# A change to a kernel

A Trainium2 kernel in raw Bass. Each change is traced through the code before it is run; then its result is given, and at the end why.

## The inputs

From the reference program:

~~~python
kernel_name = 'mk_hybrid_d1_jaxref_r4_1c4de5'
~~~

The reference program's inputs, by name, type and shape:

~~~text
L0_attn_a_x: float32 [1, 2048, 512]
L0_attn_a_w_project: float32 [1536, 512]
L0_attn_a_w_out: float32 [512, 512]
L0_attn_b_time_decay: float32 [512]
L0_attn_b_time_first: float32 [512]
L0_attn_b_time_mix_k: float32 [1, 1, 512]
L0_attn_b_time_mix_v: float32 [1, 1, 512]
L0_attn_b_time_mix_r: float32 [1, 1, 512]
L0_attn_b_key_w: float32 [512, 512]
L0_attn_b_value_w: float32 [512, 512]
L0_attn_b_receptance_w: float32 [512, 512]
L0_attn_b_output_w: float32 [512, 512]
L0_ffn_gate_w: float32 [512, 32]
L0_ffn_w_gate: float32 [32, 512, 352]
L0_ffn_w_up: float32 [32, 512, 352]
L0_ffn_w_down: float32 [32, 352, 512]
L0_ffn_sw_gate: float32 [512, 704]
L0_ffn_sw_up: float32 [512, 704]
L0_ffn_sw_down: float32 [704, 512]
~~~

## The kernel

This version passes the check below. Parts that the changes do not touch are left out, as marked.

~~~python
from contextlib import ExitStack
import numpy as np
import concourse.bass as bass
from concourse import mybir
F32 = mybir.dt.float32
F32R = mybir.dt.float32r
BF16 = mybir.dt.bfloat16
I32 = mybir.dt.int32
U32 = mybir.dt.uint32
ALU = mybir.AluOpType
ACT = mybir.ActivationFunctionType
AX = mybir.AxisListType
P = 128
T = 2048
D = 512
KD = D // P
# ... lines 17 to 27 left out
        self.eng, self.sem, self.n = eng, sem, 0
    def step(self, instruction):
        instruction.then_inc(self.sem, 1)
        self.n += 1
    def wait(self):
        self.eng.wait_ge(self.sem, self.n)
    def link(self, instruction):
        self.step(instruction)
        self.wait()
# ... lines 37 to 39 left out
    def sem(self, name):
        self.sems.append(self.nc.alloc_semaphore(name=name))
        return self.sems[-1]
# ... lines 43 to 93 left out
        def sb(name, shape, dt=F32):
            return s.enter_context(nc.sbuf_tensor(name, shape, dt))
# ... lines 96 to 100 left out
        hi = sb("a_hi", [P, NS, BW], F32R)
        lo = sb("a_lo", [P, NS, BW], F32R)
        norm = Norm(k, "a_norm", s)
        p_turn = s.enter_context(nc.psum_tensor("a_p_turn", [P, 2, BW], F32))
# ... lines 105 to 111 left out
        turned = k.sem("a_turned")
# ... lines 113 to 216 left out
def stage_attention(k, ident, values, qk_hi, qk_lo, shift_rows, heads_out):
# ... lines 218 to 237 left out
    with ExitStack() as s:
        def sb(name, shape, dt=F32):
            return s.enter_context(nc.sbuf_tensor(name, shape, dt))
# ... lines 241 to 253 left out
        shift = sb("b_shift", [P, 2, NT])
# ... lines 255 to 260 left out
        p_turn = s.enter_context(nc.psum_tensor("b_p_turn", [P, BW], F32))
# ... lines 262 to 265 left out
        loaded = [k.sem(f"b_stack_loaded{i}") for i in range(2)]
# ... lines 267 to 269 left out
        rows_ready = k.sem("b_rows_ready")
# ... lines 271 to 284 left out
        LOADED = 6 * 16
# ... lines 286 to 493 left out
def stage_attn_out(k, x, wo, ident, heads, resid):
    nc = k.nc
    with ExitStack() as s:
        def sb(name, shape, dt=F32):
            return s.enter_context(nc.sbuf_tensor(name, shape, dt))
        w = sb("c_w", [P, KD, D])
        heads_t = sb("c_heads_t", [P, 2, KD, P])
        p_turn = s.enter_context(nc.psum_tensor("c_p_turn", [P, 2, KD, P], F32))
        p_mm = s.enter_context(nc.psum_tensor("c_p_mm", [P, 2, D], F32))
        x_loaded, w_loaded = k.sem("c_x_loaded"), k.sem("c_w_loaded")
        turned, turned_copied = k.sem("c_turned"), k.sem("c_turned_copied")
        product, added = k.sem("c_product"), k.sem("c_added")
        with nc.Block() as block:
# ... lines 507 to 524 left out
            def _(pe):
# ... lines 526 to 533 left out
                for t in range(NT):
# ... lines 535 to 537 left out
                    if t >= 2:
                        pe.wait_ge(added, t - 1)
# ... lines 540 to 542 left out
E = 32
TOPK = 6
# ... lines 545 to 547 left out
M = 352
SM = 2 * M
FULL = SM // P
# ... lines 551 to 574 stand in the diff
    nc = k.nc
    with ExitStack() as s:
        def sb(what, shape, dt=F32):
            return s.enter_context(nc.sbuf_tensor(f"{name}_{what}", shape, dt))
# ... lines 579 to 585 left out
        NG = 2
        act_gate = sb("act_gate", [P, NG, BW])
        up = sb("up", [P, NG, BW])
        hidden = sb("hidden", [P, 2, FULL + 1, BW])
        down = sb("down", [P, 2, D])
# ... lines 591 to 602 left out
        weight = sb("weight", [P, NT, TOPK])
        chosen = sb("chosen", [P, TOPK, NT, E])
        taken = sb("taken", [P, NT, E])
# ... lines 606 to 612 stand in the diff
        zeros_b = sb("zeros_b", [P, P], BF16)
        base = sb("base", [P, NT, E])
        total = sb("total", [P, E])
        tiles_i = sb("tiles_i", [P, E], I32)
        tiles_f = sb("tiles_f", [P, E])
        ones_e = sb("ones_e", [P, E])
        end = sb("end", [P, E])
        place = sb("place", [P, NT, E])
# ... lines 621 to 624 left out
        tile_of = sb("tile_of", [P, TOPK, NT])
        row_of = sb("row_of", [P, TOPK, NT])
        NR = 3
        row_hot = sb("row_hot", [P, NR, P])
        tile_hot = sb("tile_hot", [P, NR, 2, TILES])
# ... lines 630 to 639 stand in the diff
        p_count = s.enter_context(nc.psum_tensor(f"{name}_p_count", [P, NT, E], F32))
        p_table = s.enter_context(nc.psum_tensor(f"{name}_p_table", [P, 2 * TILES], F32))
        turn_banks = [p_down[:], p_count[:].rearrange("p t e -> p (t e)")]
        def sem(what):
            return k.sem(f"{name}_{what}")
        w_loaded, gate_loaded = sem("w_loaded"), sem("gate_loaded")
        consts, pool_steps, steps = sem("consts"), sem("pool_steps"), sem("vector_steps")
        normed, turned, xT_ready = sem("normed"), sem("turned"), sem("xT_ready")
# ... lines 648 to 654 stand in the diff
        xn_stored, spare_stored = [sem(f"xn_stored{i}") for i in range(2)], sem("spare_stored")
        NF = FULL + 1
# ... lines 657 to 659 left out
        with nc.Block() as block:
            @block.sync
            def _(sp):
                sp.dma_start(wg[:], gate_w).then_inc(gate_loaded, 16)
                sp.dma_start(wup[:], shared_up).then_inc(w_loaded, 16)
                sp.dma_start(wdown[:, 0:FULL, :], shared_down[0:FULL * P, :].rearrange("(c p) d -> p c d", p=P)).then_inc(w_loaded, 16)
                sp.dma_start(wdown[0:TAIL, FULL, :], shared_down[FULL * P:SM, :]).then_inc(w_loaded, 16)
# ... lines 667 to 681 left out
            def _(pool):
# ... lines 683 to 685 left out
                pool.memset(zero_row[:], 0.0).then_inc(consts, 1)
                pool.memset(ones_e[:], 1.0).then_inc(consts, 1)
                pool.memset(base[:, 0, :], 0.0).then_inc(consts, 1)
# ... lines 689 to 695 stand in the diff
                pool.affine_select(out=before_b[:], in_=zeros_b[:], compare_op=ALU.is_ge, fill=1.0, base=0,
                                   pattern=[[-1, P]], channel_multiplier=1).then_inc(consts, 1)
                for b in range(NB):
                    for f in range(NF):
# ... lines 700 to 705 left out
                        pool.tensor_tensor(hidden[0:z, b % 2, f, :], act_gate[0:z, n % NG, :], up[0:z, n % NG, :], ALU.mult).then_inc(hidden_ready, 1)
# ... lines 707 to 739 left out
            def _(v):
# ... lines 741 to 792 left out
                v.tensor_copy(place[:], p_count[:]).then_inc(before_read, 1)
                v.wait_ge(total_ready, 1)
                for t in range(1, NT):
                    chain.link(v.tensor_tensor(base[:, t, :], base[:, t - 1, :], p_count[:, t - 1, :], ALU.add))
                chain.link(v.tensor_tensor(total[:], base[:, NT - 1, :], p_count[:, NT - 1, :], ALU.add))
# ... lines 798 to 803 stand in the diff
                chain.link(v.tensor_tensor(place[:], place[:], base[:], ALU.add))
                chain.link(v.tensor_tensor(place[:], place[:], total[:].unsqueeze(1).to_broadcast([P, NT, E]), ALU.add))
# ... lines 806 to 812 left out
                for n, (kk, t) in enumerate(hots):
                    r = n % NR
# ... lines 815 to 822 stand in the diff
                chain.step(v.memset(disp.row_weights[:, TILES:], 0.0))
                chain.link(v.tensor_scalar(unfilled[:], table[:, 0, :], 0.0, spare1[:], ALU.is_equal, ALU.mult))
# ... lines 825 to 849 stand in the diff
                    n = b * NF + f
                    z = size_of(f)
# ... lines 852 to 898 left out
                count = p_count[:].rearrange("p t e -> p (t e)")
                pe.matmul(count, before_b[:], taken_b[:], start=True, stop=True).then_inc(before_ready, 1)
                pe.wait_ge(before_read, 1)
                pe.matmul(count, ones_b[:], taken_b[:], start=True, stop=True).then_inc(total_ready, 1)
                shared_block(1)
                tables(0, len(hots) // 2)
# ... lines 905 to 931 stand in the diff
        p_hid = s.enter_context(nc.psum_tensor(f"{name}_p_hid", [P, MC, P], F32))
# ... lines 933 to 1135 stand in the diff
    K_, V_, R_ = range(3)
    with ExitStack() as s:
        def sb(what, shape, dt=F32):
            return s.enter_context(nc.sbuf_tensor(f"r_{what}", shape, dt))
# ... lines 1140 to 1161 left out
        p_turn = s.enter_context(nc.psum_tensor("r_p_turn", [P, 2, BW], F32))
        p_mm = s.enter_context(nc.psum_tensor("r_p_mm", [P, 4, BW], F32))
        p_out = s.enter_context(nc.psum_tensor("r_p_out", [P, 2, D], F32))
        def sem(what):
            return k.sem(f"r_{what}")
        x_loaded, vec_loaded, w_loaded, wo_loaded = sem("x_loaded"), sem("vec_loaded"), sem("w_loaded"), sem("wo_loaded")
        steps, w_exp, normed, turned, xT_ready = sem("vector_steps"), sem("w_exp"), sem("normed"), sem("turned"), sem("xT_ready")
        scaled, mixed_ready, product, copied = sem("scaled"), sem("mixed_ready"), sem("product"), sem("copied")
        pp_ready, keep_exponent, peak_ready = sem("pp_ready"), sem("keep_exponent"), sem("peak_ready")
        take_exponent, e1_exponent, e2_exponent, ev_ready, weights_ready, e_ready = sem("take_exponent"), sem("e1_exponent"), sem("e2_exponent"), sem("ev_ready"), sem("weights_ready"), sem("e_ready")
        scans_done, fraction_ready, y_ready, pool_steps = sem("scans_done"), sem("fraction_ready"), sem("y_ready"), sem("pool_steps")
# ... lines 1173 to 1411 left out
def on_partitions(w):
    return np.ascontiguousarray(w.reshape(-1, P, w.shape[-1]).transpose(1, 0, 2))
def lay_ffn(inputs):
# ... lines 1415 to 1428 stand in the diff
         ("time_decay", "time_first", "time_mix_k", "time_mix_v", "time_mix_r", "key_w", "value_w", "receptance_w", "output_w")}
    column = lambda v: v.reshape(KD, P).T
    return {
        "mixes": np.ascontiguousarray(np.stack([column(a["time_mix_" + n]) for n in "kvr"], 1)),
        "decay": np.ascontiguousarray(column(a["time_decay"])),
        "first": np.ascontiguousarray(column(a["time_first"])),
# ... lines 1435 to 1443 stand in the diff
        k = Kernel(nc)
        qk_hi, qk_lo = k.dram("qk_hi", [2 * D, T]), k.dram("qk_lo", [2 * D, T])
        shift_rows = k.dram("shift_rows", [2, T])
        ident = ctx.enter_context(nc.sbuf_tensor("ident", [P, P], F32))[:]
        def layer(n, fill):
            xn_rows, acc_rows = k.dram(f"xn_rows{n}", [ROWS, D]), k.dram(f"acc_rows{n}", [ROWS, D])
            with ExitStack() as s:
                disp = Dispatch(k, s, f"disp{n}")
                with ExitStack() as r:
                    resid = r.enter_context(nc.sbuf_tensor(f"resid{n}", [P, NT, D], F32))
# ... lines 1454 to 1460 stand in the diff
            with ExitStack() as s:
                values = s.enter_context(nc.sbuf_tensor("values", [P, NT, D], F32))
# ... lines 1463 to 1474 left out
        def load(resid):
            with nc.Block() as block:
                @block.sync
                def _(sp):
                    sp.dma_start(resid[:], rows(time_mixed)).then_inc(resid_loaded, 16)
                    sp.wait_ge(resid_loaded, 16)
# ... lines 1481 to 1487 left out
def kernel(**inputs):
    import concourse.bacc as bacc
    from concourse.bass_utils import run_bass_kernel_spmd
    ffn, rwkv = lay_ffn(inputs), lay_rwkv(inputs)
    x = np.ascontiguousarray(np.asarray(inputs["L0_attn_a_x"]))
    laid_out = {
        "x": x,
# ... lines 1495 to 1501 stand in the diff
    nc = bacc.Bacc("TRN2", target_bir_lowering=False, num_devices=1)
    arrays, args = {}, []
# ... lines 1504 to 1510 left out
~~~

## The check

Each version is built for the chip and then run in the instruction-level simulator with its race detector on. The run must end, and the outputs must be finite and agree with the reference within bounds. A version can fail by a data race, a semaphore race, a deadlock, NaN or inf, wrong values, a read of memory that it has not written, or a refusal by the build. The simulator fills memory that was never written with NaN and refuses most reads of bytes that still belong to an earlier tile.

## Change 1, to the kernel above

~~~diff
--- before.py
+++ after.py
@@ -551,24 +551,29 @@
 TAIL = SM - FULL * P
 MC = -(-M // P)
 MTAIL = M - (MC - 1) * P
-MAX_TILES = (T * TOPK - E) // P + E
-TILES = P
+MIN_TILES = 2
+MAX_TILES = T * TOPK // P + MIN_TILES * E
+TILES = MAX_TILES
 PER_TURN = 6
 MAX_TURNS = -(-(MAX_TILES - 2) // PER_TURN)
-COLUMNS = 2 + MAX_TURNS * PER_TURN + 3
-assert MAX_TILES <= TILES
+AHEAD = 5
+COLUMNS = 2 + MAX_TURNS * PER_TURN + AHEAD + 1
 ROWS = T + P
 UP = KD * 2 * M
 WORDS = UP + MC * D
-SLOTS = 3
+PIECE = WORDS // 2
+RAW = 2
+SPLIT = 3
 class Dispatch:
     def __init__(self, k, scope, name):
         def sb(what, shape, dt):
             return scope.enter_context(k.nc.sbuf_tensor(f"{name}_{what}", shape, dt))
         self.row_ids = sb("row_ids", [P, COLUMNS], I32)
         self.row_weights = sb("row_weights", [P, COLUMNS], F32)
-        self.tile_expert = sb("tile_expert", [1, COLUMNS], I32)
-        self.tile_slot = sb("tile_slot", [1, COLUMNS], I32)
+        self.weights_at = sb("weights_at", [1, COLUMNS], I32)
+        self.piece_from = sb("piece_from", [1, COLUMNS], I32)
+        self.piece_to = sb("piece_to", [1, COLUMNS], I32)
+        self.piece_expert = sb("piece_expert", [1, COLUMNS], I32)
         self.n_turns = sb("n_turns", [1, 1], I32)
         self.release = sb("release", [1, E], I32)
 def stage_router(k, name, ident, resid, gate_w, shared_up, shared_down, xn_rows, acc_rows, disp):
@@ -606,7 +611,7 @@
         taken_b = sb("taken_b", [P, NT * E], BF16)
         iota_e = sb("iota_e", [P, E])
         iota_p = sb("iota_p", [P, P])
-        own_p = sb("own_p", [P, 1])
+        iota_t = sb("iota_t", [P, COLUMNS])
         token1 = sb("token1", [P, NT])
         before_b = sb("before_b", [P, P], BF16)
         ones_b = sb("ones_b", [P, P], BF16)
@@ -630,10 +635,11 @@
         table = sb("table", [P, 2, TILES])
         unfilled = sb("unfilled", [P, TILES])
         spare1 = sb("spare1", [P, 1])
-        ended = sb("ended", [P, E])
-        of_tile = sb("of_tile", [P, 3])
-        third_i = sb("third_i", [P, 1], I32)
-        third_f = sb("third_f", [P, 1])
+        expert_of = sb("expert_of", [1, COLUMNS])
+        begin_of = sb("begin_of", [1, COLUMNS])
+        piece_of = sb("piece_of", [1, COLUMNS])
+        quotient_i = sb("quotient_i", [1, COLUMNS], I32)
+        quotient = sb("quotient", [1, COLUMNS])
         p_mm = s.enter_context(nc.psum_tensor(f"{name}_p_mm", [P, 4, BW], F32))
         p_down = s.enter_context(nc.psum_tensor(f"{name}_p_down", [P, D], F32))
         p_logits = s.enter_context(nc.psum_tensor(f"{name}_p_logits", [P, NT, E], F32))
@@ -648,7 +654,6 @@
         logits_ready, top_ready, exp_ready = sem("logits_ready"), sem("top_ready"), sem("exp_ready")
         taken_ready, before_ready, before_read, total_ready = sem("taken_ready"), sem("before_ready"), sem("before_read"), sem("total_ready")
         hot_ready, hot_used = sem("hot_ready"), sem("hot_used")
-        column_ready, row_ready = sem("column_ready"), sem("row_ready")
         product, gate_act, up_copied, hidden_ready = sem("product"), sem("gate_act"), sem("up_copied"), sem("hidden_ready")
         down_ready, down_copied, acc_ready = sem("down_ready"), sem("down_copied"), sem("acc_ready")
         acc_stored = [sem(f"acc_stored{i}") for i in range(2)]
@@ -689,7 +694,7 @@
                 pool.memset(beaten[:], 0.0).then_inc(consts, 1)
                 pool.iota(iota_e[:], [[1, E]], base=0, channel_multiplier=0, allow_small_or_imprecise_dtypes=True).then_inc(consts, 1)
                 pool.iota(iota_p[:], [[1, P]], base=0, channel_multiplier=0, allow_small_or_imprecise_dtypes=True).then_inc(consts, 1)
-                pool.iota(own_p[:], [[1, 1]], base=0, channel_multiplier=1, allow_small_or_imprecise_dtypes=True).then_inc(consts, 1)
+                pool.iota(iota_t[:], [[1, COLUMNS]], base=0, channel_multiplier=0, allow_small_or_imprecise_dtypes=True).then_inc(consts, 1)
                 pool.iota(spare1[:], [[1, 1]], base=T + 1, channel_multiplier=1, allow_small_or_imprecise_dtypes=True).then_inc(consts, 1)
                 pool.iota(token1[:], [[P, NT]], base=1, channel_multiplier=1, allow_small_or_imprecise_dtypes=True).then_inc(consts, 1)
                 pool.memset(rank[:], 0.0).then_inc(consts, 1)
@@ -798,6 +803,7 @@
                 chain.link(v.tensor_scalar(tiles_i[:], total[:], float(P - 1), None, ALU.add))
                 chain.link(v.tensor_scalar(tiles_i[:], tiles_i[:], 7, None, ALU.arith_shift_right))
                 chain.link(v.tensor_copy(tiles_f[:], tiles_i[:]))
+                chain.link(v.tensor_scalar(tiles_f[:], tiles_f[:], float(MIN_TILES), None, ALU.max))
                 chain.link(v.tensor_tensor_scan(end[:], ones_e[:], tiles_f[:], 0.0, ALU.mult, ALU.add))
                 chain.link(v.tensor_tensor(total[:], end[:], tiles_f[:], ALU.subtract))
                 chain.link(v.tensor_scalar(total[:], total[:], float(P), None, ALU.mult))
@@ -815,8 +821,8 @@
                     if n >= NR:
                         v.wait_ge(hot_used, n - NR + 1)
                     v.tensor_scalar(row_hot[:, r, :], iota_p[:], row_of[:, kk, t:t + 1], None, ALU.is_equal).then_inc(hot_ready, 1)
-                    v.tensor_scalar(tile_hot[:, r, 0, :], iota_p[:], tile_of[:, kk, t:t + 1], token1[:, t:t + 1], ALU.is_equal, ALU.mult).then_inc(hot_ready, 1)
-                    v.tensor_scalar(tile_hot[:, r, 1, :], iota_p[:], tile_of[:, kk, t:t + 1], weight[:, t, kk:kk + 1], ALU.is_equal, ALU.mult).then_inc(hot_ready, 1)
+                    v.tensor_scalar(tile_hot[:, r, 0, :], iota_t[:, 0:TILES], tile_of[:, kk, t:t + 1], token1[:, t:t + 1], ALU.is_equal, ALU.mult).then_inc(hot_ready, 1)
+                    v.tensor_scalar(tile_hot[:, r, 1, :], iota_t[:, 0:TILES], tile_of[:, kk, t:t + 1], weight[:, t, kk:kk + 1], ALU.is_equal, ALU.mult).then_inc(hot_ready, 1)
                 v.wait_ge(hot_used, len(hots))
                 chain.link(v.tensor_copy(table[:].rearrange("p a t -> p (a t)"), p_table[:]))
                 chain.step(v.tensor_copy(disp.row_weights[:, 0:TILES], table[:, 1, :]))
@@ -825,25 +831,43 @@
                 chain.link(v.tensor_tensor(unfilled[:], unfilled[:], table[:, 0, :], ALU.add))
                 chain.step(v.tensor_scalar(disp.row_ids[:, TILES:], spare1[:].to_broadcast([P, COLUMNS - TILES]), -1.0, None, ALU.add))
                 chain.step(v.tensor_scalar(disp.row_ids[:, 0:TILES], unfilled[:], -1.0, None, ALU.add))
-                chain.link(v.tensor_scalar(ended[:], end[:], own_p[:], None, ALU.is_le))
-                chain.link(v.tensor_reduce(of_tile[:, 0:1], ended[:], AX.X, ALU.add))
-                chain.link(v.tensor_scalar(of_tile[:, 0:1], of_tile[:, 0:1], float(E - 1), None, ALU.min))
-                chain.link(v.tensor_scalar(third_i[:], of_tile[:, 0:1], 171.0, None, ALU.mult))
-                chain.link(v.tensor_scalar(third_i[:], third_i[:], 9, None, ALU.arith_shift_right))
-                chain.link(v.tensor_copy(third_f[:], third_i[:]))
-                chain.link(v.scalar_tensor_tensor(of_tile[:, 1:2], third_f[:], -float(SLOTS), of_tile[:, 0:1], ALU.mult, ALU.add))
-                v.tensor_scalar(of_tile[:, 1:2], of_tile[:, 1:2], float(WORDS), None, ALU.mult).then_inc(column_ready, 1)
-                v.wait_ge(row_ready, 1)
-                chain.step(v.tensor_copy(disp.tile_expert[:, 0:TILES], p_table[0:1, 0:TILES]))
-                chain.step(v.tensor_copy(disp.tile_slot[:, 0:TILES], p_table[0:1, TILES:2 * TILES]))
-                chain.step(v.memset(disp.tile_expert[:, TILES:], 0))
-                chain.step(v.memset(disp.tile_slot[:, TILES:], 0))
-                chain.step(v.memset(disp.release[:], 1))
-                chain.wait()
+                compared = chosen[0:1].rearrange("p k t e -> p (k t e)")
+                HALF = -(-COLUMNS // 2)
+                for first in (0, HALF):
+                    n = min(HALF, COLUMNS - first)
+                    ended = compared[:, 0:n * E].rearrange("p (t e) -> p t e", e=E)
+                    ends = end[0:1].unsqueeze(1).to_broadcast([1, n, E])
+                    chain.link(v.tensor_tensor(ended, ends, iota_t[0:1, first:first + n].unsqueeze(2).to_broadcast([1, n, E]), ALU.is_le))
+                    chain.link(v.tensor_reduce(expert_of[:, first:first + n], ended, AX.X, ALU.add))
+                    chain.link(v.tensor_tensor(ended, ended, ends, ALU.mult))
+                    chain.link(v.tensor_reduce(begin_of[:, first:first + n], ended, AX.X, ALU.max))
+                def multiple_of(out, of, modulus, by, add):
+                    scaled, shift = (171.0, 9) if modulus == 3 else (1.0, 1)
+                    chain.link(v.tensor_scalar(quotient_i[:], of, scaled, None, ALU.mult))
+                    chain.link(v.tensor_scalar(quotient_i[:], quotient_i[:], shift, None, ALU.arith_shift_right))
+                    chain.link(v.tensor_copy(quotient[:], quotient_i[:]))
+                    chain.link(v.scalar_tensor_tensor(quotient[:], quotient[:], -float(modulus), of, ALU.mult, ALU.add))
+                    chain.link(v.scalar_tensor_tensor(out[:, 0:COLUMNS - 1], quotient[:, 1:COLUMNS], float(by), add[:, 1:COLUMNS], ALU.mult, ALU.add))
+                chain.link(v.tensor_scalar(expert_of[:], expert_of[:], float(E - 1), None, ALU.min))
+                chain.link(v.tensor_scalar(quotient_i[:], expert_of[:], 171.0, None, ALU.mult))
+                chain.link(v.tensor_scalar(quotient_i[:], quotient_i[:], 9, None, ALU.arith_shift_right))
+                chain.link(v.tensor_copy(quotient[:], quotient_i[:]))
+                chain.link(v.scalar_tensor_tensor(quotient[:], quotient[:], -float(SPLIT), expert_of[:], ALU.mult, ALU.add))
+                chain.link(v.tensor_scalar(disp.weights_at[:], quotient[:], float(WORDS), None, ALU.mult))
+                chain.link(v.tensor_tensor(piece_of[:], iota_t[0:1], begin_of[:], ALU.subtract))
+                chain.link(v.tensor_scalar(piece_of[:], piece_of[:], 1.0, float(PIECE), ALU.min, ALU.mult))
+                chain.link(v.tensor_scalar(expert_of[:], expert_of[:], 1.0, None, ALU.add))
+                for table_row in (disp.piece_from, disp.piece_to, disp.piece_expert):
+                    chain.step(v.memset(table_row[:, COLUMNS - 1:], 0))
+                multiple_of(disp.piece_from, expert_of[:], RAW, WORDS, piece_of)
+                multiple_of(disp.piece_to, expert_of[:], SPLIT, WORDS, piece_of)
+                chain.link(v.tensor_scalar(disp.piece_expert[:, 0:COLUMNS - 1], expert_of[:, 1:COLUMNS], float(E - 1), None, ALU.min))
                 assert PER_TURN == 6 and all(n * 171 >> 10 == n // 6 for n in range(TILES + PER_TURN))
+                assert all(n * 171 >> 9 == n // 3 for n in range(E + 1))
                 chain.link(v.tensor_scalar(disp.n_turns[:], end[0:1, E - 1:E], PER_TURN - 3.0, 171.0, ALU.add, ALU.mult))
                 chain.link(v.tensor_scalar(disp.n_turns[:], disp.n_turns[:], 10, None, ALU.arith_shift_right))
-                chain.link(v.tensor_scalar(disp.release[:, SLOTS:E], end[0:1, 0:E - SLOTS], 1.0, None, ALU.add))
+                chain.step(v.memset(disp.release[:, 0:SPLIT], MIN_TILES))
+                chain.link(v.tensor_scalar(disp.release[:, SPLIT:E], end[0:1, 0:E - SPLIT], float(MIN_TILES), None, ALU.add))
             @block.tensor
             def _(pe):
                 def shared_up(b, f):
@@ -905,27 +929,25 @@
                 shared_block(2)
                 tables(len(hots) // 2, len(hots))
                 shared_block(3)
-                pe.wait_ge(column_ready, 1)
-                for i in range(2):
-                    m = pe.matmul(p_table[0:1, i * TILES:(i + 1) * TILES], of_tile[:, i:i + 1], ident, start=True, stop=True)
-                m.then_inc(row_ready, 1)
-def stage_experts(k, name, ident, up_w, down_w, xn_rows, acc_rows, disp):
+def stage_experts(k, name, ident, weights, xn_rows, acc_rows, disp):
     nc = k.nc
     with ExitStack() as s:
         def sb(what, shape, dt=F32):
             return s.enter_context(nc.sbuf_tensor(f"{name}_{what}", shape, dt))
-        ring = sb("ring", [P, SLOTS * WORDS])
-        rows_in = sb("rows_in", [P, 2, D])
-        rows_t = sb("rows_t", [P, 2, KD, P])
+        NROWS, NY = 6, 3
+        raw = sb("raw", [P, RAW * WORDS])
+        hi = sb("hi", [P, SPLIT * WORDS], F32R)
+        lo = sb("lo", [P, SPLIT * WORDS], F32R)
+        rows_in = sb("rows_in", [P, NROWS, D])
+        rows_hi = sb("rows_hi", [P, 2, KD, P], F32R)
+        rows_lo = sb("rows_lo", [P, 2, KD, P], F32R)
         gate = sb("gate", [P, 2, M])
         hidden = sb("hidden", [P, 2, MC * P])
         hidden_hi = sb("hidden_hi", [P, 2, MC, P], F32R)
         hidden_lo = sb("hidden_lo", [P, 2, MC, P], F32R)
-        down_hi = sb("down_hi", [P, 2, MC, D], F32R)
-        down_lo = sb("down_lo", [P, 2, MC, D], F32R)
-        y = sb("y", [P, 2, D])
-        ids_in = sb("ids_in", [P, 2], I32)
-        ids_out = sb("ids_out", [P, 2], I32)
+        y = sb("y", [P, NY, D])
+        ids_in = sb("ids_in", [P, NROWS], I32)
+        ids_out = sb("ids_out", [P, NROWS], I32)
         p_turn = s.enter_context(nc.psum_tensor(f"{name}_p_turn", [P, KD, P], F32))
         p_gate = s.enter_context(nc.psum_tensor(f"{name}_p_gate", [P, 2, BW], F32))
         p_up = s.enter_context(nc.psum_tensor(f"{name}_p_up", [P, 2, BW], F32))
@@ -933,203 +955,235 @@
         p_y = s.enter_context(nc.psum_tensor(f"{name}_p_y", [P, 2, D], F32))
         def sem(what):
             return k.sem(f"{name}_{what}")
-        consts, loaded, gathered, turned, rows_ready = sem("consts"), sem("loaded"), [sem(f"gathered{i}") for i in range(2)], sem("turned"), sem("rows_ready")
-        products_ready, gate_ready, hidden_ready, hidden_turned, hidden_copied = sem("products_ready"), sem("gate_ready"), sem("hidden_ready"), sem("hidden_turned"), sem("hidden_copied")
-        hidden_hi_ready, down_hi_ready, down_lo_ready, down_free = sem("hidden_hi_ready"), sem("down_hi_ready"), sem("down_lo_ready"), sem("down_free")
-        down_order = sem("down_order")
+        consts, loaded = sem("consts"), sem("loaded")
+        gathered = [sem(f"gathered{i}") for i in range(NROWS)]
+        turned, rows_hi_ready, rows_lo_ready = sem("turned"), sem("rows_hi_ready"), sem("rows_lo_ready")
+        split_hi_ready, split_done = sem("split_hi_ready"), sem("split_done")
+        products_ready, gate_ready, hidden_ready, hidden_turned = sem("products_ready"), sem("gate_ready"), sem("hidden_ready"), sem("hidden_turned")
+        hidden_hi_ready, hidden_lo_ready = sem("hidden_hi_ready"), sem("hidden_lo_ready")
         tiles_done, y_ready, y_free, added = sem("tiles_done"), sem("y_ready"), sem("y_free"), sem("added")
         ids_in_ready, ids_out_ready = sem("ids_in_ready"), sem("ids_out_ready")
-        slot_free, gather_order, add_order = sem("slot_free"), sem("gather_order"), sem("add_order")
-        LOADED = 3 * 16
+        raw_free, gather_order, add_order, hi_free = sem("raw_free"), sem("gather_order"), sem("add_order"), sem("hi_free")
+        FIRST_PIECES = 3
         def number(eng, ap, most):
             return eng.value_load(ap, min_val=0, max_val=most)
         def turns(eng):
             return number(eng, disp.n_turns[0:1, 0:1], MAX_TURNS)
-        def down_weights(eng, t):
-            at = number(eng, disp.tile_slot[0:1, bass.ds(t, 1)], (SLOTS - 1) * WORDS) + UP
-            whole = (MC - 1) * D
-            return ring[:, bass.ds(at, whole)].rearrange("p (c d) -> p c d", d=D), ring[0:MTAIL, bass.ds(at + whole, D)]
+        def at_tile(eng, table, t, most):
+            return number(eng, table[0:1, bass.ds(t, 1)], most)
+        def in_turn(r, q):
+            return r * PER_TURN + 2 + q
         with nc.Block() as block:
             @block.sync
             def _(sp):
-                with sp.Fori(0, E) as e:
-                    sp.wait_ge(tiles_done, number(sp, disp.release[0:1, bass.ds(e, 1)], TILES))
-                    sp.sem_inc(slot_free, 1)
-                    at = (e % SLOTS) * WORDS
-                    sp.dma_start(ring[:, bass.ds(at, UP)], up_w[bass.ds(e, 1), :, :].rearrange("e p w -> (e p) w")).then_inc(loaded, 16)
-                    sp.dma_start(ring[:, bass.ds(at + UP, (MC - 1) * D)].rearrange("p (c d) -> p c d", d=D),
-                                 down_w[bass.ds(e, 1), 0:(MC - 1) * P, :].rearrange("e (c p) d -> p (e c) d", p=P)).then_inc(loaded, 16)
-                    sp.dma_start(ring[0:MTAIL, bass.ds(at + UP + (MC - 1) * D, D)],
-                                 down_w[bass.ds(e, 1), (MC - 1) * P:M, :].rearrange("e p d -> (e p) d")).then_inc(loaded, 16)
-                    sp.wait_ge(loaded, (e + 1) * LOADED)
-                    sp.sem_inc(slot_free, 1)
+                def load(e, at):
+                    sp.dma_start(raw[:, bass.ds(at, WORDS)], weights[bass.ds(e, 1), :, :].rearrange("e p w -> (e p) w")).then_inc(loaded, 16)
+                for e in range(RAW):
+                    load(e, e * WORDS)
+                    sp.wait_ge(loaded, (e + 1) * 16)
+                with sp.Fori(RAW, E) as e:
+                    sp.wait_ge(split_done, number(sp, disp.release[0:1, bass.ds(e, 1)], TILES + MIN_TILES))
+                    sp.sem_inc(raw_free, 1)
+                    load(e, (e % RAW) * WORDS)
+                    sp.wait_ge(loaded, (e + 1) * 16)
+                    sp.sem_inc(raw_free, 1)
             @block.gpsimd
             def _(pool):
-                def gather(t, i):
-                    pool.tensor_copy(ids_in[:, i:i + 1], disp.row_ids[:, bass.ds(t, 1)]).then_inc(ids_in_ready, 1)
-                    pool.wait_ge(ids_in_ready, t + 1)
-                    pool.sem_inc(gather_order, 1)
+                def gather(i):
                     pool.indirect_dma_start(out=rows_in[:, i, :], out_offset=None, in_=xn_rows,
                                             in_offset=bass.IndirectOffsetOnAxis(ap=ids_in[:, i:i + 1].bitcast(U32), axis=0)).then_inc(gathered[i], 16)
-                def add(t, i):
-                    if not (isinstance(t, int) and t == 0):
-                        pool.wait_ge(added, t * 16)
-                        pool.sem_inc(y_free, 1)
-                    pool.tensor_copy(ids_out[:, i:i + 1], disp.row_ids[:, bass.ds(t, 1)]).then_inc(ids_out_ready, 1)
-                    pool.wait_ge(ids_out_ready, t + 1)
-                    pool.wait_ge(y_ready, t + 1)
-                    pool.sem_inc(add_order, 1)
-                    pool.indirect_dma_start(out=acc_rows, out_offset=bass.IndirectOffsetOnAxis(ap=ids_out[:, i:i + 1].bitcast(U32), axis=0),
+                def add(i, c):
+                    pool.indirect_dma_start(out=acc_rows, out_offset=bass.IndirectOffsetOnAxis(ap=ids_out[:, c:c + 1].bitcast(U32), axis=0),
                                             in_=y[:, i, :], in_offset=None, compute_op=ALU.add).then_inc(added, 16)
                 n_turns = turns(pool)
                 pool.memset(hidden[:], 0.0).then_inc(consts, 1)
-                pool.sem_inc(y_free, 2)
-                gather(0, 0)
-                gather(1, 1)
+                pool.sem_inc(y_free, NY)
+                pool.tensor_copy(ids_in[:], disp.row_ids[:, 0:NROWS]).then_inc(ids_in_ready, 1)
+                pool.wait_ge(ids_in_ready, 1)
+                for t in range(NROWS):
+                    gather(t)
+                pool.tensor_copy(ids_in[:, 0:1], disp.row_ids[:, NROWS:NROWS + 1]).then_inc(ids_in_ready, 1)
+                pool.tensor_copy(ids_out[:, 0:2], disp.row_ids[:, 0:2]).then_inc(ids_out_ready, 1)
+                pool.wait_ge(ids_out_ready, 1)
+                pool.wait_ge(y_ready, 1)
+                add(0, 0)
+                pool.wait_ge(ids_in_ready, 2)
                 pool.wait_ge(turned, 1)
-                gather(2, 0)
-                pool.wait_ge(turned, 2)
-                gather(3, 1)
-                add(0, 0)
-                pool.wait_ge(turned, 3)
-                gather(4, 0)
+                gather(0)
+                pool.wait_ge(added, 16)
+                pool.sem_inc(y_free, 1)
+                pool.wait_ge(y_ready, 2)
                 add(1, 1)
                 with pool.Fori(0, MAX_TURNS) as r:
                     with pool.If(r < n_turns):
+                        pool.tensor_copy(ids_in[:], disp.row_ids[:, bass.ds(r * PER_TURN + 2 + AHEAD, PER_TURN)]).then_inc(ids_in_ready, 1)
+                        pool.tensor_copy(ids_out[:], disp.row_ids[:, bass.ds(r * PER_TURN + 2, PER_TURN)]).then_inc(ids_out_ready, 1)
+                        pool.wait_ge(ids_in_ready, r + 3)
+                        pool.sem_inc(gather_order, 1)
+                        pool.wait_ge(ids_out_ready, r + 2)
+                        pool.sem_inc(add_order, 1)
                         for q in range(PER_TURN):
-                            t, i = r * PER_TURN + 2 + q, q % 2
-                            pool.wait_ge(turned, t + 2)
-                            gather(t + 3, 1 - i)
-                            add(t, i)
-                pool.wait_ge(gathered[0], (n_turns * (PER_TURN // 2) + 3) * 16)
+                            t = in_turn(r, q)
+                            pool.wait_ge(turned, t)
+                            pool.sem_inc(gather_order, 1)
+                            pool.indirect_dma_start(out=rows_in[:, (2 + q + AHEAD) % NROWS, :], out_offset=None, in_=xn_rows,
+                                                    in_offset=bass.IndirectOffsetOnAxis(ap=ids_in[:, q:q + 1].bitcast(U32), axis=0)).then_inc(gathered[(2 + q + AHEAD) % NROWS], 16)
+                            pool.wait_ge(added, t * 16)
+                            pool.sem_inc(y_free, 1)
+                            pool.wait_ge(y_ready, t + 1)
+                            pool.sem_inc(add_order, 1)
+                            add((2 + q) % NY, q)
+                pool.wait_ge(gathered[0], (n_turns + 2) * 16)
                 pool.sem_inc(gather_order, 1)
-                pool.wait_ge(gathered[1], (n_turns * (PER_TURN // 2) + 2) * 16)
-                pool.sem_inc(gather_order, 1)
+                for i in range(1, NROWS):
+                    pool.wait_ge(gathered[i], (n_turns + 1) * 16)
+                    pool.sem_inc(gather_order, 1)
                 pool.wait_ge(added, (n_turns * PER_TURN + 2) * 16)
                 pool.sem_inc(add_order, 1)
             @block.scalar
             def _(act):
                 def copy_rows(t, i):
                     act.wait_ge(turned, t + 1)
-                    act.activation(rows_t[:, i, :, :], p_turn[:], ACT.Copy).then_inc(rows_ready, 1)
+                    act.activation(rows_hi[:, i, :, :], p_turn[:], ACT.Copy).then_inc(rows_hi_ready, 1)
                 def silu(t, i):
                     act.wait_ge(products_ready, 2 * t + 1)
                     act.activation(gate[:, i, :], p_gate[:, i, 0:M], ACT.Silu).then_inc(gate_ready, 1)
-                def split_down(t, i):
-                    expert = number(act, disp.tile_expert[0:1, bass.ds(t, 1)], E - 1)
-                    whole, tail = down_weights(act, t)
-                    act.wait_ge(loaded, (expert + 1) * LOADED)
-                    if not (isinstance(t, int) and t == 0):
-                        act.sem_inc(down_free, 1)
-                        act.wait_ge(tiles_done, t)
-                    act.sem_inc(down_free, 1)
-                    act.activation(down_hi[:, i, 0:MC - 1, :], whole, ACT.Copy).then_inc(down_hi_ready, 1)
-                    act.activation(down_hi[0:MTAIL, i, MC - 1, :], tail, ACT.Copy).then_inc(down_hi_ready, 1)
-                def scale_y(t, i):
-                    act.wait_ge(tiles_done, t + 2)
+                def split_next(t):
+                    expert = at_tile(act, disp.piece_expert, t, E - 1)
+                    source = at_tile(act, disp.piece_from, t, RAW * WORDS - PIECE)
+                    place = at_tile(act, disp.piece_to, t, SPLIT * WORDS - PIECE)
+                    act.wait_ge(loaded, (expert + 1) * 16)
+                    act.sem_inc(hi_free, 1)
+                    if not isinstance(t, int):
+                        act.wait_ge(tiles_done, t - 1)
+                        act.sem_inc(hi_free, 1)
+                    act.activation(hi[:, bass.ds(place, PIECE)], raw[:, bass.ds(source, PIECE)], ACT.Copy).then_inc(split_hi_ready, 1)
+                def copy_hidden(t, i):
+                    act.wait_ge(hidden_turned, t + 1)
+                    act.activation(hidden_hi[:, i, :, :], p_hid[:], ACT.Copy).then_inc(hidden_hi_ready, 1)
+                def scale_y(t, i, n):
+                    act.wait_ge(tiles_done, t + 1)
                     act.wait_ge(y_free, t + 1)
-                    act.activation(y[:, i, :], p_y[:, i, :], ACT.Copy, scale=disp.row_weights[:, bass.ds(t, 1)]).then_inc(y_ready, 1)
+                    act.activation(y[:, n, :], p_y[:, i, :], ACT.Copy, scale=disp.row_weights[:, bass.ds(t, 1)]).then_inc(y_ready, 1)
                 n_turns = turns(act)
                 copy_rows(0, 0)
+                act.wait_ge(loaded, 16)
+                for piece in range(2):
+                    act.activation(hi[:, piece * PIECE:(piece + 1) * PIECE], raw[:, piece * PIECE:(piece + 1) * PIECE], ACT.Copy).then_inc(split_hi_ready, 1)
                 copy_rows(1, 1)
-                silu(0, 0)
-                split_down(0, 0)
-                def tile(t, i):
-                    act.wait_ge(products_ready, 2 * t)
-                    copy_rows(t + 1, 1 - i)
-                    silu(t, i)
-                    split_down(t, i)
-                    scale_y(t - 1, 1 - i)
-                tile(1, 1)
+                act.wait_ge(loaded, 32)
+                act.activation(hi[:, WORDS:WORDS + PIECE], raw[:, WORDS:WORDS + PIECE], ACT.Copy).then_inc(split_hi_ready, 1)
+                for t in range(2):
+                    silu(t, t)
+                    split_next(t)
+                    if t >= 1:
+                        scale_y(t - 1, 1 - t, t - 1)
+                    copy_hidden(t, t)
+                    copy_rows(t + 2, t)
                 with act.Fori(0, MAX_TURNS) as r:
                     with act.If(r < n_turns):
                         for q in range(PER_TURN):
-                            t, i = r * PER_TURN + 2 + q, q % 2
-                            tile(t, i)
-                scale_y(n_turns * PER_TURN + 1, 1)
+                            t, i = in_turn(r, q), q % 2
+                            silu(t, i)
+                            split_next(t)
+                            scale_y(t - 1, 1 - i, (1 + q) % NY)
+                            copy_hidden(t, i)
+                            copy_rows(t + 2, i)
+                scale_y(n_turns * PER_TURN + 1, 1, 1)
             @block.vector
             def _(v):
+                def rest_of_rows(t, i):
+                    v.wait_ge(rows_hi_ready, t + 1)
+                    v.tensor_tensor(rows_lo[:, i, :, :], p_turn[:], rows_hi[:, i, :, :].bitcast(F32), ALU.subtract).then_inc(rows_lo_ready, 1)
                 def multiply(t, i):
                     v.wait_ge(gate_ready, t + 1)
                     v.wait_ge(products_ready, 2 * t + 2)
                     v.tensor_tensor(hidden[:, i, 0:M], gate[:, i, :], p_up[:, i, 0:M], ALU.mult).then_inc(hidden_ready, 1)
-                def copy_hidden(t, i):
-                    v.wait_ge(hidden_turned, t + 1)
-                    v.tensor_copy(hidden_hi[:, i, :, :], p_hid[:]).then_inc(hidden_hi_ready, 1)
+                def rest_of_piece(t):
+                    source = at_tile(v, disp.piece_from, t, RAW * WORDS - PIECE)
+                    place = at_tile(v, disp.piece_to, t, SPLIT * WORDS - PIECE)
+                    v.wait_ge(split_hi_ready, FIRST_PIECES + t + 1)
+                    v.tensor_tensor(lo[:, bass.ds(place, PIECE)], raw[:, bass.ds(source, PIECE)], hi[:, bass.ds(place, PIECE)].bitcast(F32),
+                                    ALU.subtract).then_inc(split_done, 1)
+                def rest_of_hidden(t, i):
                     v.wait_ge(hidden_hi_ready, t + 1)
-                    v.tensor_tensor(hidden_lo[:, i, :, :], p_hid[:], hidden_hi[:, i, :, :].bitcast(F32), ALU.subtract).then_inc(hidden_copied, 1)
-                def split_down(t, i):
-                    whole, tail = down_weights(v, t)
-                    v.wait_ge(down_hi_ready, 2 * t + 2)
-                    v.tensor_tensor(down_lo[:, i, 0:MC - 1, :], whole, down_hi[:, i, 0:MC - 1, :].bitcast(F32), ALU.subtract).then_inc(down_lo_ready, 1)
-                    v.tensor_tensor(down_lo[0:MTAIL, i, MC - 1, :], tail, down_hi[0:MTAIL, i, MC - 1, :].bitcast(F32), ALU.subtract).then_inc(down_lo_ready, 1)
+                    v.tensor_tensor(hidden_lo[:, i, :, :], p_hid[:], hidden_hi[:, i, :, :].bitcast(F32), ALU.subtract).then_inc(hidden_lo_ready, 1)
                 n_turns = turns(v)
                 v.wait_ge(consts, 1)
+                rest_of_rows(0, 0)
+                for n, at in enumerate((0, PIECE)):
+                    v.wait_ge(split_hi_ready, n + 1)
+                    v.tensor_tensor(lo[:, at:at + PIECE], raw[:, at:at + PIECE], hi[:, at:at + PIECE].bitcast(F32), ALU.subtract).then_inc(split_done, 1)
+                rest_of_rows(1, 1)
+                v.wait_ge(split_hi_ready, FIRST_PIECES)
+                v.tensor_tensor(lo[:, WORDS:WORDS + PIECE], raw[:, WORDS:WORDS + PIECE], hi[:, WORDS:WORDS + PIECE].bitcast(F32), ALU.subtract).then_inc(split_done, 1)
                 for t in range(2):
                     multiply(t, t)
-                    split_down(t, t)
-                    copy_hidden(t, t)
+                    rest_of_piece(t)
+                    rest_of_hidden(t, t)
+                    rest_of_rows(t + 2, t)
                 with v.Fori(0, MAX_TURNS) as r:
                     with v.If(r < n_turns):
                         for q in range(PER_TURN):
-                            t, i = r * PER_TURN + 2 + q, q % 2
+                            t, i = in_turn(r, q), q % 2
                             multiply(t, i)
-                            split_down(t, i)
-                            copy_hidden(t, i)
+                            rest_of_piece(t)
+                            rest_of_hidden(t, i)
+                            rest_of_rows(t + 2, i)
             @block.tensor
             def _(pe):
-                def turn_rows(t, i, count):
-                    pe.wait_ge(gathered[i], count * 16)
-                    for c in range(KD):
-                        m = pe.transpose(p_turn[:, c, :], rows_in[:, i, c * P:(c + 1) * P], ident)
+                def turn_rows(n, i, count):
+                    pe.wait_ge(gathered[n], count * 16)
+                    for c in range(KD):
+                        m = pe.transpose(p_turn[:, c, :], rows_in[:, n, c * P:(c + 1) * P], ident)
                     m.then_inc(turned, 1)
-                def up(t, i):
-                    expert = number(pe, disp.tile_expert[0:1, bass.ds(t, 1)], E - 1)
-                    at = number(pe, disp.tile_slot[0:1, bass.ds(t, 1)], (SLOTS - 1) * WORDS)
-                    pe.wait_ge(loaded, (expert + 1) * LOADED)
-                    pe.wait_ge(rows_ready, t + 1)
+                def up(t, i, at):
+                    pe.wait_ge(split_done, t + 2)
+                    pe.wait_ge(rows_lo_ready, t + 1)
                     for g, p_g in enumerate((p_gate, p_up)):
-                        for c in range(KD):
-                            m = pe.matmul(p_g[:, i, 0:M], rows_t[:, i, c, :], ring[:, bass.ds(at + (c * 2 + g) * M, M)],
-                                          start=(c == 0), stop=(c == KD - 1))
+                        parts = [(c, x, w) for c in range(KD) for x, w in ((rows_hi, hi), (rows_hi, lo), (rows_lo, hi))]
+                        for n, (c, x, w) in enumerate(parts):
+                            m = pe.matmul(p_g[:, i, 0:M], x[:, i, c, :], w[:, bass.ds(at + (c * 2 + g) * M, M)],
+                                          start=(n == 0), stop=(n == len(parts) - 1))
                         m.then_inc(products_ready, 1)
                 def turn_hidden(t, i):
                     pe.wait_ge(hidden_ready, t + 1)
                     for c in range(MC):
                         m = pe.transpose(p_hid[:, c, :], hidden[:, i, c * P:(c + 1) * P], ident)
                     m.then_inc(hidden_turned, 1)
-                def down(t, i):
-                    pe.wait_ge(hidden_copied, t + 1)
-                    pe.sem_inc(down_order, 1)
-                    pe.wait_ge(down_lo_ready, 2 * t + 2)
-                    parts = [(c, h, w) for c in range(MC) for h, w in ((hidden_hi, down_hi), (hidden_hi, down_lo), (hidden_lo, down_hi))]
-                    for c, h, w in parts:
+                def down(t, i, at):
+                    pe.wait_ge(hidden_lo_ready, t + 1)
+                    parts = [(c, x, w) for c in range(MC) for x, w in ((hidden_hi, hi), (hidden_hi, lo), (hidden_lo, hi))]
+                    for n, (c, x, w) in enumerate(parts):
                         z = P if c < MC - 1 else MTAIL
-                        m = pe.matmul(p_y[:, i, :], h[0:z, i, c, :], w[0:z, i, c, :],
-                                      start=((c, h, w) == parts[0]), stop=((c, h, w) == parts[-1]))
+                        m = pe.matmul(p_y[:, i, :], x[0:z, i, c, :], w[0:z, bass.ds(at + UP + c * D, D)],
+                                      start=(n == 0), stop=(n == len(parts) - 1))
                     m.then_inc(tiles_done, 1)
-                pe.sem_inc(tiles_done, 1)
+                def where(t):
+                    return at_tile(pe, disp.weights_at, t, (SPLIT - 1) * WORDS)
                 n_turns = turns(pe)
                 turn_rows(0, 0, 1)
-                pe.wait_ge(rows_ready, 1)
+                pe.wait_ge(rows_lo_ready, 1)
                 turn_rows(1, 1, 1)
-                up(0, 0)
+                up(0, 0, where(0))
                 turn_hidden(0, 0)
-                pe.wait_ge(rows_ready, 2)
-                turn_rows(2, 0, 2)
-                up(1, 1)
+                pe.wait_ge(rows_lo_ready, 2)
+                turn_rows(2, 0, 1)
+                up(1, 1, where(1))
+                down(0, 0, where(0))
+                turn_hidden(1, 1)
+                pe.wait_ge(rows_lo_ready, 3)
+                turn_rows(3, 1, 1)
                 with pe.Fori(0, MAX_TURNS) as r:
                     with pe.If(r < n_turns):
                         for q in range(PER_TURN):
-                            t, i = r * PER_TURN + 2 + q, q % 2
-                            down(t - 2, i)
-                            turn_hidden(t - 1, 1 - i)
-                            pe.wait_ge(rows_ready, t + 1)
-                            turn_rows(t + 1, 1 - i, r * (PER_TURN // 2) + (3 + q) // 2 + 1)
-                            up(t, i)
-                down(n_turns * PER_TURN, 0)
-                turn_hidden(n_turns * PER_TURN + 1, 1)
-                down(n_turns * PER_TURN + 1, 1)
+                            t, i = in_turn(r, q), q % 2
+                            up(t, i, where(t))
+                            down(t - 1, 1 - i, where(t - 1))
+                            turn_hidden(t, i)
+                            pe.wait_ge(rows_lo_ready, t + 2)
+                            turn_rows((4 + q) % NROWS, i, r + (4 + q) // NROWS + 1)
+                down(n_turns * PER_TURN + 1, 1, where(n_turns * PER_TURN + 1))
 NEG = -1e38
 def stage_rwkv(k, ident, x_rows, mixes, decay, first, w_kvr, w_out, out_rows):
     nc = k.nc
@@ -1415,14 +1469,15 @@
     a = {n: np.asarray(inputs["L0_ffn_" + n]) for n in ("gate_w", "w_gate", "w_up", "w_down", "sw_gate", "sw_up", "sw_down")}
     pair = np.stack([a["w_gate"], a["w_up"]], 2)
     pair = pair.reshape(E, KD, P, 2 * M).transpose(0, 2, 1, 3)
+    down = np.pad(a["w_down"], ((0, 0), (0, MC * P - M), (0, 0)))
+    down = down.reshape(E, MC, P, D).transpose(0, 2, 1, 3).reshape(E, P, MC * D)
     shared = np.stack([a["sw_gate"], a["sw_up"]], 1)
     shared = shared.reshape(KD, P, 2, SM).transpose(1, 0, 2, 3)
     return {
         "gate_w": on_partitions(a["gate_w"]),
         "sup": np.ascontiguousarray(shared),
         "sdown": np.ascontiguousarray(a["sw_down"]),
-        "upw": np.ascontiguousarray(pair.reshape(E, P, UP)),
-        "downw": np.ascontiguousarray(a["w_down"]),
+        "experts": np.ascontiguousarray(np.concatenate([pair.reshape(E, P, UP), down], 2)),
     }
 def lay_rwkv(inputs):
     a = {n: np.asarray(inputs["L0_attn_b_" + n]) for n in
@@ -1435,9 +1490,9 @@
         "wkvr": np.ascontiguousarray(np.stack([on_partitions(a[n].T) for n in ("key_w", "value_w", "receptance_w")], 1)),
         "wout": on_partitions(a["output_w"].T),
     }
-OPERANDS = ["x", "w_project", "w_attn_out", "gate_w", "shared_up", "shared_down", "expert_up", "expert_down",
+OPERANDS = ["x", "w_project", "w_attn_out", "gate_w", "shared_up", "shared_down", "expert_weights",
             "mixes", "decay", "first", "w_kvr", "w_rwkv_out"]
-def build(nc, x, w_project, w_attn_out, gate_w, shared_up, shared_down, expert_up, expert_down,
+def build(nc, x, w_project, w_attn_out, gate_w, shared_up, shared_down, expert_weights,
           mixes, decay, first, w_kvr, w_rwkv_out, out):
     x2, out2 = x.rearrange("b t d -> (b t) d"), out.rearrange("b t d -> (b t) d")
     with ExitStack() as ctx:
@@ -1454,7 +1509,7 @@
                     fill(resid)
                     stage_router(k, f"f{n}", ident, resid, gate_w, shared_up, shared_down, xn_rows, acc_rows, disp)
                     k.end_stage()
-                stage_experts(k, f"g{n}", ident, expert_up, expert_down, xn_rows, acc_rows, disp)
+                stage_experts(k, f"g{n}", ident, expert_weights, xn_rows, acc_rows, disp)
                 k.end_stage()
             return acc_rows[0:T, :]
         def attention(resid):
@@ -1495,7 +1550,7 @@
         "w_project": on_partitions(np.asarray(inputs["L0_attn_a_w_project"]).T),
         "w_attn_out": on_partitions(np.asarray(inputs["L0_attn_a_w_out"]).T),
         "gate_w": ffn["gate_w"], "shared_up": ffn["sup"], "shared_down": ffn["sdown"],
-        "expert_up": ffn["upw"], "expert_down": ffn["downw"],
+        "expert_weights": ffn["experts"],
         "mixes": rwkv["mixes"], "decay": rwkv["decay"], "first": rwkv["first"],
         "w_kvr": rwkv["wkvr"], "w_rwkv_out": rwkv["wout"],
     }
~~~

### Trace

1. The hunks, in order.
- Constants: MAX_TILES = 96 + 64 = 160, TILES 160, MAX_TURNS 27, COLUMNS 2+162+6 = 170, WORDS 4352, PIECE 2176. `Dispatch` gains `weights_at`, `piece_from`, `piece_to`, `piece_expert`.
- Router buffers: `own_p` becomes `iota_t`, `of_tile` and the third buffers become `expert_of`, `begin_of`, `piece_of`, `quotient*`. `column_ready` and `row_ready` go.
- Router code: one iota swapped for another, `tiles_f` raised to at least 2, tile_hot compares against `iota_t[:, 0:TILES]`, and the tables are computed on partition 0. The PE tail goes.
- Experts: a raw ring of 2 and hi/lo rings of 3, 6 row slots, 3 y slots, and all five engine programs.
- Host: up and padded down weights joined into one operand.

2. Space. Experts: raw 34816, hi+lo 104448, rows_in 12288, rows_hi/lo 8192, gate 2816, hidden 3072, hidden_hi/lo 6144, y 6144, ids 48, which gives 177968 bytes. `disp` adds 4212 and `ident` 512, for 182692. The Trainium skill's SBUF page gives about 208 KiB usable, 212992 bytes, so it fits. `p_table` is 320 fp32 = 1280 bytes, inside one bank. The router grows by only a few KiB.

3. Tile count. max(2, ceil(n/128)) ≤ n/128 + 2, so the sum is at most 160. n_turns = (end+3)//6 ≤ 163//6 = 27. The largest id column read is 26·6+7+5 = 168, below 170. `compared` needs 85·32 = 2720 elements of the 3072 in `chosen`. Pool swaps one `consts` increment for one, so that count stays. `row_ready` and its wait both go.

4. Piece tables. Tile t splits piece min(t+1−begin, 1) of expert e(t+1)+1. Before the loop, expert 0 whole and piece 0 of expert 1 are split (3 pieces). Tile 0 reads column 1: expert 1, piece 1. With two tiles per expert, tile 1 reads column 2: expert 2, piece 0. The first tile of expert x, number end[x−1], waits `split_done` ≥ end[x−1]+2, which is rest_of_piece(end[x−1]−2), the last split of x. That is complete.

5. Raw release. Load e overwrites expert e−2, last split at tile end[e−3]−2, when `split_done` is end[e−3]+2. `release[SPLIT:E]` is end[e−3]+2 and `release[2]` is 2. Both match. The maximum 162 equals TILES+MIN_TILES. Past the last expert, `piece_expert` clamps to 31, and expert 32 goes to slot 2, while 31 is in slot 1. No deadlock shows: load 31 needs splits up to tile end[28]−2, before anything waits for it.

6. Could the hi write at tile t hit weights PE still reads? The slot's old expert is e(t+1)−2. Every expert has at least 2 tiles, so its last tile is at most t−2, and `act.wait_ge(tiles_done, t - 1)` covers exactly tiles 0..t−2. Closed.

7. Could the hi write hit weights DVE still reads? With three or more tiles for an expert, columns t and t+1 both give piece 1 of the same next expert. ACT's split_next(t) then writes `hi[:, bass.ds(place, PIECE)]` at the same place that DVE's rest_of_piece(t−1) reads through `hi[...].bitcast(F32)`. Example: expert 0 has 3 tiles, so columns 1 and 2 both give expert 1, piece 1, place 4352+2176 = 6528. Tile 0 and tile 1 write the same bytes.
What does ACT know of DVE before split_next(t)?
- silu(t) waits `products_ready` 2t+1, from up(t). up(t) waits `split_done` ≥ t+2; rest_of_piece(k) brings the count to k+4, so this covers k = t−2 only.
- up(t) also waits `rows_lo_ready` ≥ t+1, which is rest_of_rows(t), issued in DVE iteration t−2.
- copy_hidden(t−1) waits for turn_hidden(t−1), which waits `hidden_ready` ≥ t, from multiply(t−1). DVE issues that before rest_of_piece(t−1).
- copy_rows(t+1) waits for turn_rows of tile t+1, behind `rows_lo_ready` ≥ t+1: iteration t−2 again.
- `tiles_done` ≥ t−1 ends with down(t−2), which waits `hidden_lo_ready` ≥ t−1. down(t−1), which would cover the read, comes after up(t) on PE.
- `loaded` for the repeated expert was already reached.
None orders rest_of_piece(t−1) before ACT's write. The engines are independent per the Trainium skill's architecture page, so this is an unordered write after read. `hi_free` has no waiter.

8. Must it occur? 12288 assignments over 32 experts cannot all be at most 256 (that holds 8192), so some expert has at least 3 tiles. If it is the last expert, the expert-32 piece repeats too. The bytes rewritten are equal, so values would probably survive, but the accesses remain unordered.

9. Pool indices. `ids_in[:, 0:1]` is recopied right after gathers 0..5 are issued, with no wait on `gathered[0]`. In turn r+1, `pool.tensor_copy(ids_in[:], ...)` follows the gather of tile 6r+12 with waits only up to `y_ready` 6r+8 and `added` (6r+7)·16, neither covering that gather. `ids_out[:]` is likewise rewritten while the last add may be in flight. Whether the index read belongs to issue or to the DMA's lifetime the Trainium skill does not say exactly; it is a second possible race.

10. Row slots: gather t+5 goes to (7+q)%6, last used by tile t−1, and `turned` ≥ t covers it. PE's count r+(4+q)//6+1 equals (t+2)//6+1. y slots: scale_y(3) needs `y_free` 4, given after add 0 finishes. p_hid: down(t) waits `hidden_lo_ready` before turn_hidden(t+1) overwrites. p_turn is guarded by `rows_lo_ready`. p_up and gate: up(t+2) waits `split_done` t+4, which follows multiply(t). p_y: down(t+2) follows copy_hidden(t+2), which is after scale_y(t). All closed.

11. Weighing. Space, tables, releases and PSUM handovers hold. The repeated split writes hi on ACT with nothing ordering DVE's previous read of the same bytes, in every routing by the count in step 8. The index buffers add a possible second race. A data race is forecast; the residual chance is that a detector does not object to it.

Verdict before the run: it fails with a data race (chance of passing: 23 in 100).

### Result

The version failed with a data race.

~~~text
RaceCondition: Single-core race (core 0)
WRITE(g1_ids_in) without proper synchronization with prior op READ(g1_ids_in) that updates g1_gathered0 to 16, but this WRITE only waited on g1_gathered0 >= 0 since its last clear or decrement (944 increments before that are not counted).
Prior Instruction I-5946 :  PL DMACopy out=[dt.float32@g1_rows_in_set:[[3072, 128], [1, 512]]] in=[dt.float32@xn_rows1_set:[[512, 2176], [1, 512]], dt.uint32@g1_ids_in_set:[[6, 128], [1, 1]], R[Pool_last_index_5944]] queue=qPoolDynamic mode=Copy oob_is_err=True cce_op=AluOpType.bypass single_packet=False ant_dge_precooked=False  update:S[g1_gathered0]+=16
Current Instruction I-5962 :  PL TensorCopy out=[dt.int32@g1_ids_in_set:[[6, 128], [1, 1]]] in=[dt.int32@disp1_row_ids_set+6:[[170, 128], [1, 1]]]  update:S[g1_ids_in_ready]++1
~~~

## Trying a fix

Step 9: I-5962 is the recopy of `ids_in[:, 0:1]`; I-5946 is slot 0's first gather, whose `g1_gathered0` 16 Pool never awaited. Completion waits must precede this and both turn-top index copies. Step 7's hi rewrite needs `split_done` of t+3 on ACT.

~~~diff
--- before.py
+++ after.py
@@ -1003,4 +1003,6 @@
                 for t in range(NROWS):
                     gather(t)
+                pool.wait_ge(gathered[0], 16)
+                pool.sem_inc(gather_order, 1)
                 pool.tensor_copy(ids_in[:, 0:1], disp.row_ids[:, NROWS:NROWS + 1]).then_inc(ids_in_ready, 1)
                 pool.tensor_copy(ids_out[:, 0:2], disp.row_ids[:, 0:2]).then_inc(ids_out_ready, 1)
@@ -1017,4 +1019,11 @@
                 with pool.Fori(0, MAX_TURNS) as r:
                     with pool.If(r < n_turns):
+                        pool.wait_ge(gathered[0], (r + 2) * 16)
+                        pool.sem_inc(gather_order, 1)
+                        for i in range(1, NROWS):
+                            pool.wait_ge(gathered[i], (r + 1) * 16)
+                            pool.sem_inc(gather_order, 1)
+                        pool.wait_ge(added, in_turn(r, 0) * 16)
+                        pool.sem_inc(add_order, 1)
                         pool.tensor_copy(ids_in[:], disp.row_ids[:, bass.ds(r * PER_TURN + 2 + AHEAD, PER_TURN)]).then_inc(ids_in_ready, 1)
                         pool.tensor_copy(ids_out[:], disp.row_ids[:, bass.ds(r * PER_TURN + 2, PER_TURN)]).then_inc(ids_out_ready, 1)
@@ -1053,4 +1062,6 @@
                     source = at_tile(act, disp.piece_from, t, RAW * WORDS - PIECE)
                     place = at_tile(act, disp.piece_to, t, SPLIT * WORDS - PIECE)
+                    act.wait_ge(split_done, t + 3)
+                    act.sem_inc(hi_free, 1)
                     act.wait_ge(loaded, (expert + 1) * 16)
                     act.sem_inc(hi_free, 1)
~~~

Before turn r, slot 0 has had r+2 gathers, the other slots r+1, and 6r+2 adds have been issued, so each new Pool wait names work already issued and cannot deadlock. ACT's t+3 is the count after `rest_of_piece(t - 1)`, which needs nothing later from ACT. The risk left is a further fault that the first message hid, or too few registers for the added wait values; neither shows in the printed lines. Chance of passing: 77 in 100.

The patched version passed the check.

The run confirms that the patched version is free of the reported race; it was not run on a chip. The index and split waits cure by real order, though no run tested them apart. The try's "Pool never awaited" is too strong: Pool waits for `gathered[0]` at the program's end, just not before the copy. The `added` wait also holds back the turn's first gather, an overlap given up, though only `ids_out` needs it.

## Why change 1 failed

Deciding rule, from the message: for the check, a DMA that Pool issued holds its offset operand until a wait, directly or through another engine, or an explicit GpSimd drain implies its completion. Before the change, `gather(2, 0)` copied its column after `pool.wait_ge(turned, 1)`, which PE raises only once the slot's gather has landed; `add` waited for `added` first.

Chip harm is unclear: Q7 cores generate the descriptors, and five gathers stand between the pair, so the column may already have been read when the copy runs.

The trace in hindsight. The forecast of a data race was right. Its leading cause, step 7, is not the reported one; step 9 holds the exact pair. Step 11 ranks this pair too low, as "a possible second race": the prologue copy is straight-line code, unordered for every routing. The message settles step 9's doubt for the checker, not for the chip. Step 7 recounts correctly: `split_done` t+2 reaches rest_of_piece(t-2), while rest_of_piece(t-1) needs t+3. The patched version adds `act.wait_ge(split_done, t + 3)`, exactly that count, so this gap is closed there; no run tested that wait alone.

To carry over. When per-tile index copies are batched or hoisted ahead of indirect DMAs, check that each rewrite of an offset column follows a wait that implies completion of every DMA issued to read its old contents, as well as checking the data slot.
